# A change to a kernel

A Trainium2 kernel in raw Bass. Each change is traced through the code before it is run; then its result is given, and at the end why.

## The inputs

The reference program's inputs, by name, type and shape:

~~~text
x: float32 [16, 128, 1024]
ctx_4096: float32 [16, 128, 1024]
g_xattn: float32 [1]
g_ffn: float32 [1]
L0_xattn_weight: float32 [128, 128, 3]
L0_ffn_gate_w: float32 [1024, 8]
L0_ffn_up_w: float32 [1024, 2048]
L0_ffn_down_w: float32 [2048, 1024]
L0_ffn_fc1_w: float32 [1024, 512]
L0_ffn_fc2_w: float32 [512, 1024]
L0_ffn_expert_w: float32 [512, 512]
L0_ffn_ln_gamma: float32 [1024]
L0_ffn_ln_beta: float32 [1024]
~~~

## The kernel

This version passes the check below. Parts that the changes do not touch are left out, as marked.

~~~python
from contextlib import ExitStack
import concourse.bass as bass
from concourse import mybir
ALU = mybir.AluOpType
ACT = mybir.ActivationFunctionType
AX = mybir.AxisListType
F32 = mybir.dt.float32
F16 = mybir.dt.float16
BF16 = mybir.dt.bfloat16
I32 = mybir.dt.int32
RMAX = bass.bass_isa.ReduceOp.max
RADD = bass.bass_isa.ReduceOp.add
P = 128
# ... lines 14 to 19 left out
WX, WG, WF1, WUP, W2E, WDN = range(6)
LO, HI = 0, 1
def flamingo_block(nc, x, ctx, g_xattn, g_ffn, w_xattn, w_gate, w_up, w_down, w_fc1, w_fc2,
                   w_expert, ln_gamma, ln_beta, out):
    B, C, T = x.shape
    INT = w_up.shape[1]
    LAT = w_fc1.shape[1]
    NE = w_gate.shape[1]
    KB = T // P
    IT = INT // P
    LT = LAT // P
    BB = 4
    NB = B // BB
    TOK = BB * C
    UT = LT + IT
    HALF = T // 2
    G = 3
    NR = 4
    CH = T // 32
    UIN = 16 * G * G
    with ExitStack() as es:
# ... lines 41 to 44 left out
        def sem(name):
            return es.enter_context(nc.semaphore(name))
        pair_dram = nc.dram_tensor("pair_scratch", (UT, P, 2 * KB * P), F16, kind="Internal").ap()
        side_dram = nc.dram_tensor("side_scratch", (B * T + 2,), F32, kind="Internal").ap()
# ... lines 49 to 55 stand in the diff
        w2_raw = sb("w2", [P, LT, T], F32)
        w2 = w2_raw[:, :, :].bitcast(F16).rearrange("p l (s h) -> p l s h", s=2)
        gate = sb("gate", [P, KB, 2 * NE], F16)
        wx = sb("wx", [P, G, 2, P], F16)
        xT_f = sb("xT", [P, KB * TOK], F32)
# ... lines 61 to 68 left out
        lgb = sb("lgb", [P, LT * TOK + 2 * T], F32)
# ... lines 70 to 72 left out
        bet = lgb[:, LT * TOK + T:]
# ... lines 74 to 77 left out
        home = sb("home", [P, BB, T], F32)
# ... lines 79 to 81 left out
        hi_tmp = work[:, 1, :].bitcast(F16).rearrange("p (b h) -> p b h", b=2)
        y = sb("y", [P, T], F32)
        scr_a = sb("scr", [P, T], F32)
        sides_a = sb("sides", [P, T + 2], F32)
        side_a = sb("sim_side", [P, T + 2], F32)
        squares = [y[:, :].bitcast(BF16), sides_a[:, 0:T].bitcast(BF16)]
# ... lines 88 to 91 left out
        scr = [scr_a[:, :], spare[3][:, 0:T]]
# ... lines 93 to 97 left out
        sim_self = [ring_f[:, 3, :], bet]
# ... lines 99 to 110 left out
        amx = sb("amx", [P, 8], F32)
        fro = sb("fro", [P, LT + IT], F32)
        amr = sb("amr", [P, 8], F32)
        wexp = sb("wexp", [P, 8], I32)
        wsc = sb("wsc", [P, 8], F32)
# ... lines 116 to 122 left out
        LX, L1, LY = range(3)
# ... lines 124 to 141 left out
        dnraw_in = [sem(f"dnraw_in{k}") for k in range(IT)]
# ... lines 143 to 149 left out
        ring_in = [sem(f"ring_in{k}") for k in range(NR)]
        stg_out = [sem(f"stg_out{k}") for k in range(NR)]
# ... lines 152 to 154 left out
        amax_rdy, amax_all = sem("amax_rdy"), sem("amax_all")
        scale_rdy = sem("scale_rdy")
# ... lines 157 to 159 left out
        eT_done, eT_rdy = sem("eT_done"), sem("eT_rdy")
        w2_done, w2_out, w2_rdy = sem("w2_done"), sem("w2_out"), sem("w2_rdy")
# ... lines 162 to 168 stand in the diff
        pads_rdy = sem("pads_rdy")
        sums_done, s0_rdy, nrm_rdy, simo_rdy = sem("sums_done"), sem("s0_rdy"), sem("nrm_rdy"), sem("simo_rdy")
        var_rdy = [sem(f"var_rdy{k}") for k in range(3)]
# ... lines 172 to 178 stand in the diff
        relu_rdy, sq_hid, h_hi, h_rdy = sem("relu_rdy"), sem("sq_hid"), sem("h_hi"), sem("h_rdy")
        l_hi, l_rdy = sem("l_hi"), sem("l_rdy")
        gate_done, rw_rdy = sem("gate_done"), sem("rw_rdy")
        s_done, r_done, s_evac, r_evac = sem("s_done"), sem("r_done"), sem("s_evac"), sem("r_evac")
# ... lines 183 to 202 stand in the diff
            def ahead(value):
                return value if isinstance(value, int) else sp.snap(sp.to_reg(value))
# ... lines 205 to 220 left out
            def unfold_into(j):
                for g in range(G):
                    for k in range(G):
                        p0 = (k - P * g) % G
                        c0 = (P * g + p0) // G
                        num = (P - p0 + G - 1) // G
                        sp.dma_start(U[j % 2][p0:p0 + G * (num - 1) + 1:G, g, :, :],
                                     fp[j][c0:c0 + num, :, k:k + T]).then_inc(u_in[j % 2], 16)
            def sims_into(q, b):
                side = side_dram[bass.ds(q * T + 1, T + 1)].rearrange("(a t) -> a t", a=1)
                same = self_dram[bass.ds(q * T, T)].rearrange("(a t) -> a t", a=1)
                sp.dma_start(sim_side[b][:, 0:T + 1], side.broadcast_to([P, T + 1])).then_inc(sim_in[b], 16)
                sp.dma_start(sim_self[b], same.broadcast_to([P, T])).then_inc(sim_in[b], 16)
            def phase_a_loads(m, j):
# ... lines 235 to 237 left out
                rows, combined, hidden = ahead(32 * (m + 1)), ahead(q), ahead(IT * m)
                sp.wait_ge(f_rdy, f_count)
                sp.wait_ge(pads_rdy, pad_count)
                if j > 0:
                    sp.wait_ge(p_done, used)
                else:
                    sp.wait_ge(up_done, used)
# ... lines 245 to 251 stand in the diff
                if 1 <= j < BB - 1:
                    sp.wait_ge(home_rdy, BB * m + j)
                    load_x(m, j + 1, (j + 1) % 2)
            def first_unfold(j):
                sp.wait_ge(f_rdy, j + 1)
                sp.wait_ge(pads_rdy, 1)
                if j >= 2:
                    sp.wait_ge(p_done, 2 * (j - 1))
# ... lines 260 to 262 left out
            def first_sims(j):
                b = j % 2
# ... lines 265 to 271 stand in the diff
                sims_into(j, b)
            def up_half(n, phase_a, first=False):
                m = n + 1
                for t in range(UT):
                    if t == 0:
                        sp.wait_ge(p_done, 2 * BB * m)
                    if t == G:
                        sp.wait_ge(rs_rdy[L1], BB * m)
                    if t >= NR:
                        sp.wait_ge(up_done, UT * n + t - NR + 1)
                    if first and t < LT:
                        sp.wait_ge(fc1_out[t], 16)
                    elif first:
# ... lines 285 to 295 stand in the diff
                            load_ctx(m, 0)
                            sp.wait_ge(home_rdy, BB * m - 1)
                            load_x(m, 0, 0)
                            if not first:
# ... lines 300 to 311 stand in the diff
            sp.dma_start(g_col[:, 1:2], g_ffn.rearrange("(a b) -> a b", a=1).broadcast_to([P, 1]))\
                .then_inc(g_in, 16)
# ... lines 314 to 330 left out
            first_sims(0)
            first_sims(1)
# ... lines 333 to 345 stand in the diff
                up_half(n, True)
                for j in range(BB):
                    phase_a_loads(n + 1, j)
            up_half(NB - 1, False)
            sp.wait_ge(out_done, 16 * B)
        @block.gpsimd
        def _(pool):
            def products(m, j):
                q = BB * m + j
                pool.wait_ge(ctx_in, 16 * (q - BB + 1))
                if j > 0:
                    pool.wait_ge(prod_used, 2 * q - 1)
                else:
                    pool.wait_ge(u_in[0], UIN * (q - 2))
                pool.tensor_tensor(sides_a[:, 0:T - 1], scr[0][:, 0:T - 1], scr[0][:, 1:T], ALU.mult)
                pool.memset(sides_a[:, T - 1:T], 0.0)
                pool.drain().then_inc(prod1, 1)
                pool.tensor_tensor(scr[0], scr[0], scr[0], ALU.mult).then_inc(prod0, 1)
# ... lines 364 to 366 left out
            def pads(m):
                pool.wait_ge(part_rdy, m + 1)
                pad(0)
                pool.drain().then_inc(pads_rdy, 1)
            def finish(n, j):
# ... lines 372 to 374 left out
                pool.tensor_tensor(y[:, :], y[:, :], home[:, j, :], ALU.add)
                pool.drain().then_inc(y_fin, 1)
            def keep(m, j):
# ... lines 378 to 388 stand in the diff
            pool.memset(fold[:, :], 0.0)
# ... lines 390 to 403 left out
            for j in range(BB):
# ... lines 405 to 410 left out
                if j == 2:
                    pool.wait_ge(amax_rdy, 1)
                    pool.partition_all_reduce(amr[:, WX:WG + 1], amx[:, WX:WG + 1], P, RMAX)\
# ... lines 414 to 446 stand in the diff
                    if phase_a:
                        keep(n + 1, j)
            up_half(0, first=True)
            down_half(0, True)
            with pool.Fori(1, NB - 1) as n:
                up_half(n)
# ... lines 453 to 455 left out
        def _(act):
            def std(k, q):
                act.wait_ge(var_rdy[k], q + 1)
# ... lines 459 to 462 left out
            def f_pairs(m, j):
# ... lines 464 to 466 left out
                act.wait_ge(rs_rdy[LX], q + 1)
# ... lines 468 to 476 left out
                act.activation(scr[b], x_buf[j] if first else work[:, j % 2, :], ACT.Identity,
                               bias=rs[:, LX, 1:2] if not first else rs_x[:, 1, j:j + 1],
                               scale=rs[:, LX, 0:1] if not first else rs_x[:, 0, j:j + 1])
                act.drain()
                act.activation(fp[j if first else 0][:, 0, 1:T + 1], scr[b], ACT.Copy).then_inc(f_hi, 1)
            def x1_normal(m, j):
                first = isinstance(m, int) and m == 0
                q = BB * m + j
                act.wait_ge(rs_rdy[L1], q + 1)
                act.activation(scr[j % 2 if first else 0], x_buf[j] if first else work[:, j % 2, :],
                               ACT.Identity, bias=rs[:, L1, 1:2], scale=rs[:, L1, 0:1]).then_inc(xn_rdy, 1)
            def xt_his(m, j, h):
                bank = psM[:, :] if isinstance(m, int) and m == 0 else psP[:, h, :]
                act.wait_ge(tr_done, 2 * (BB * m + j) + h + 1)
                act.activation(xT[:, 4 * h:4 * h + 4, 0, P * j:P * j + P],
                               bank.rearrange("p (k t) -> p k t", k=4), ACT.Copy).then_inc(xt_hi, 1)
            def finish(n, j):
                q = BB * n + j
                std(LY, q)
                act.wait_ge(rs_rdy[LY], q + 1)
                act.activation(y[:, :], y[:, :], ACT.Identity, bias=rs[:, LY, 1:2],
                               scale=rs[:, LY, 0:1]).then_inc(y_nrm, 1)
# ... lines 499 to 501 left out
            def take_s(n, j, phase_a):
                act.wait_ge(s_done, BB * n + j + 1)
                if not (isinstance(n, int) and BB * n + j == 0):
                    act.wait_ge(out_done, 16 * (BB * n + j))
                act.activation(y[:, :], psS[:, :], ACT.Copy, scale=c_s).then_inc(s_evac, 1)
            def up_half(n, phase_a, first=False):
                m = n + 1
                for t in range(UT):
                    if first and t < NR:
                        for it in range(NR * t, NR * t + NR):
                            tile_hi(it)
                            if it > 0:
                                tile_out(it - 1)
                        if t == NR - 1:
                            tile_out(IT - 1)
                    if first and t == LT + 8:
                        for k in range(NR):
                            act.wait_ge(stg_out[k], 16 * (IT // NR))
                    act.wait_ge(up_done, UT * n + t + 1)
                    bank = up_bank[t % NR]
                    if t < LT:
                        act.activation(lat[:, t, 0, :], bank, ACT.Copy, scale=2.0 ** LAT_SHIFT)\
                            .then_inc(l_hi, 1)
                    else:
                        i = IT * n + t - LT
                        buf = hbuf[:, t % 2, :]
                        if t >= LT + 2:
                            act.wait_ge(h_rdy, i - 1)
                        act.activation(buf, bank, ACT.Relu, scale=2.0 ** HID_SHIFT).then_inc(relu_rdy, 1)
                        act.wait_ge(sq_hid, i + 1)
                        act.activation(hT[:, t - LT, 0, :], buf, ACT.Copy).then_inc(h_hi, 1)
                    if phase_a and t == SUMS_T + 1:
# ... lines 534 to 561 stand in the diff
                    act.wait_ge(stg_out[it % NR], 16 * (it // NR))
                act.activation(staging[:, it % NR, 0, :, :], up_raw[:, :, P * it:P * it + P], ACT.Copy,
                               scale=wsc[:, WUP:WUP + 1]).then_inc(stg_hi, 1)
            def tile_out(it):
                act.wait_ge(stg_rdy, it + 1)
                act.dma_start(pair_dram[LT + it], staging[:, it % NR].rearrange("p s k i -> p (s k i)"))\
                    .then_inc(stg_out[it % NR], 16)
            def down_half(n, phase_a):
# ... lines 570 to 585 left out
            def load_up(k):
                act.dma_start(up_raw[:, k, :], w_up[k * P:(k + 1) * P, :]).then_inc(upraw_in[k], 16)
            def up_squares(k):
                n = UP_ORDER.index(k)
                act.wait_ge(upraw_in[k], 16)
                if n >= 2:
                    act.wait_ge(sq_used, n - 1)
                elif n == 1:
                    act.wait_ge(u_in[0], UIN)
                act.activation(squares[n % 2], up_raw[:, k, :], ACT.Square).then_inc(sq_rdy, 1)
            def w2_evac(l):
                act.wait_ge(w2_done, l + 1)
                if l == 2:
# ... lines 599 to 604 stand in the diff
                act.wait_ge(prod1, j + 1)
                act.activation(ctx_first[:, j, :], ctx_first[:, j, :], ACT.Square).then_inc(prod0, 1)
                if j == 0:
                    act.wait_ge(var_rdy[LX], BB)
                    act.activation(sd_x[:, 1, :], sd_x[:, 0, :], ACT.Sqrt).then_inc(std_rdy[LX], BB)
                f_pairs(0, j)
                if j == 1:
                    for k in range(LT):
                        act.wait_ge(eT_done, k + 1)
                        act.activation(ET[:, k, :], up_bank[k], ACT.Copy).then_inc(eT_rdy, 1)
                if j == 2:
                    act.wait_ge(scale_rdy, 1)
                    act.wait_ge(wxT_done, 1)
                    act.activation(wx[:, :, 0, :], psM[:, 0:G * P].rearrange("p (g o) -> p g o", g=G), ACT.Copy,
                                   scale=wsc[:, WX:WX + 1]).then_inc(wx_hi, 1)
                    act.activation(gate[:, :, 0:NE], gate_raw, ACT.Copy, scale=wsc[:, WG:WG + 1])\
                        .then_inc(gate_hi, 1)
# ... lines 622 to 628 stand in the diff
            norms(0)
            act.wait_ge(scale_rdy, 2)
            act.wait_ge(part_rdy, 1)
            for t in range(LT):
                act.activation(fc1_staging[:, t, 0], fc1_raw[:, :, P * t:P * t + P], ACT.Copy,
                               scale=wsc[:, WF1:WF1 + 1]).then_inc(fc1_hi, 1)
            for t in range(LT):
# ... lines 636 to 644 stand in the diff
                std(L1, j)
                x1_normal(0, j)
# ... lines 647 to 662 stand in the diff
                act.wait_ge(u_in[b], 2 * UIN)
            act.wait_ge(home_rdy, BB)
            up_half(0, True, first=True)
            down_half(0, True)
            with act.Fori(1, NB - 1) as n:
                up_half(n, True)
                down_half(n, True)
            up_half(NB - 1, False)
            down_half(NB - 1, False)
        @block.vector
        def _(dve):
            def stats(k, src, mvk, sdk):
# ... lines 675 to 679 left out
                dve.tensor_scalar(sdk[:, 0:1], mvk[:, 1:2], LN_EPS, None, ALU.add).then_inc(var_rdy[k], 1)
            def scale_bias(k, q, scale, mvk, sdk, rsk):
# ... lines 682 to 693 left out
                dve.drain().then_inc(rs_rdy[k], 1)
# ... lines 695 to 697 left out
            def sum_products(m, j, which):
                first = isinstance(m, int) and m == 0
                q = BB * m + j
                if which == 1:
                    dve.wait_ge(prod1, q + 1)
                    if j == 0 and not (isinstance(m, int) and m <= 1):
                        dve.wait_ge(out_done, 16 * BB * (m - 1))
                    src = prod_first[j % 2] if first else sides_a[:, 0:T]
                else:
                    dve.wait_ge(prod0, q + 1)
                    src = ctx_first[:, j, :] if first else scr[0]
                dve.transpose(y[:, :], src).then_inc(prod_used, 1)
                dve.drain()
                dve.tensor_reduce(part[:, which, CH * j:CH * j + CH],
                                  y[:, :].rearrange("p (c a) -> p c a", a=32), AX.X, ALU.add)
                if which == 0 and j == BB - 1:
                    dve.drain().then_inc(part_rdy, 1)
                else:
                    dve.drain()
# ... lines 717 to 742 left out
            def f_los(m, j):
                first = isinstance(m, int) and m == 0
                f, pair = (scr[j % 2], fp[j]) if first else (scr[0], fp[0])
# ... lines 746 to 748 left out
            def combine(m, j):
# ... lines 750 to 757 left out
                for h in range(2):
                    t0 = HALF * h
                    dve.wait_ge(p_done, 2 * q + h + 1)
                    xh = xr[:, t0:t0 + HALF]
                    left, right = scr[b][:, 0:HALF], scr[b][:, HALF:T]
                    same = sim_self[b][:, t0:t0 + HALF]
                    dve.scalar_tensor_tensor(out=left, in0=psP[:, 0, :], scalar=c_x,
                                             in1=sim_side[b][:, t0:t0 + HALF], op0=ALU.mult, op1=ALU.mult)
                    dve.scalar_tensor_tensor(out=same, in0=psP[:, 1, :], scalar=c_x, in1=same,
                                             op0=ALU.mult, op1=ALU.mult)
                    dve.scalar_tensor_tensor(out=right, in0=psP[:, 2, :], scalar=c_x,
# ... lines 769 to 781 stand in the diff
                normalise(LX, BB * m + j, work[:, j % 2, :], 2.0 ** LOG_ACT)
            def x_stats_first():
                for j in range(BB):
                    dve.wait_ge(x_in[j] if j < 2 else x_tail_in[j - 2], 16)
                    for h in range(2):
                        dve.bn_stats(st_x[:, j, h, :], x_buf[j][:, HALF * h:HALF * h + HALF])
# ... lines 788 to 793 left out
                dve.drain().then_inc(var_rdy[LX], BB)
# ... lines 795 to 808 left out
                dve.drain().then_inc(rs_rdy[LX], BB)
            def xt_los(m, j, halves=(0, 1)):
                for h in halves:
                    bank = psM[:, :] if isinstance(m, int) and m == 0 else psP[:, h, :]
                    dve.wait_ge(xt_hi, 2 * (BB * m + j) + h + 1)
                    dst = xT[:, 4 * h:4 * h + 4, :, P * j:P * j + P]
                    dve.tensor_tensor(dst[:, :, 1, :], bank.rearrange("p (k t) -> p k t", k=4),
                                      dst[:, :, 0, :], ALU.subtract).then_inc(xt_rdy, 1)
# ... lines 817 to 825 left out
            def take_r(n, j):
# ... lines 827 to 829 left out
                dve.scalar_tensor_tensor(out=y[:, :], in0=psR[:, :], scalar=rw[:, j:j + 1], in1=y[:, :],
                                         op0=ALU.mult, op1=ALU.add).then_inc(r_evac, 1)
# ... lines 832 to 834 left out
            def routing(n):
# ... lines 836 to 839 left out
                dve.tensor_tensor(lg[:, :, :], lg[:, :, :], lgp[:, :, 1, :], ALU.add)
# ... lines 841 to 844 left out
                dve.tensor_tensor(rw[:, :], top[:, :, 0], top[:, :, 1], ALU.add)
# ... lines 846 to 857 stand in the diff
                                         scalar=wsc[:, WUP:WUP + 1], in1=staging[:, it % NR, 0, :, :],
                                         op0=ALU.mult, op1=ALU.subtract).then_inc(stg_rdy, 1)
            def norm_scale(k, c0, c1, turn):
                dve.tensor_reduce(amx[:, k:k + 1], fro[:, c0:c1], AX.X, ALU.add)
                dve.drain().then_inc(amax_rdy, 1)
                dve.wait_ge(amax_all, turn)
                pow2(k, k + 1, amr[:, k:k + 1], 2.0 ** -24, 63.5)
            def up_half(n, phase_a, first=False):
                m = n + 1
                for t in range(UT):
                    bank = up_bank[t % NR]
                    if first and t < NR:
                        for it in range(NR * t, NR * t + NR):
                            tile_lo(it)
                    if t < LT:
                        dve.wait_ge(l_hi, LT * n + t + 1)
                        dve.scalar_tensor_tensor(out=lat[:, t, 1, :], in0=bank, scalar=2.0 ** LAT_SHIFT,
                                                 in1=lat[:, t, 0, :], op0=ALU.mult, op1=ALU.subtract)\
                            .then_inc(up_evac, 1)
                    else:
                        i = IT * n + t - LT
                        dve.wait_ge(relu_rdy, i + 1)
                        dve.scalar_tensor_tensor(out=hbuf[:, t % 2, :], in0=bank, scalar=0.0,
# ... lines 881 to 890 stand in the diff
                                          ALU.subtract).then_inc(h_rdy, 1)
                    if phase_a and t == SUMS_T + 1:
                        cosines(m)
                    if phase_a and t == LNX_T:
                        x_stats(m, 0)
                    if first and t == SCALE_T:
                        dve.wait_ge(dn_sq, IT)
                        norm_scale(WDN, LT, LT + IT, 4)
                        dve.tensor_scalar(coef[:, 4:5], wp[:, WUP:WUP + 1], wp[:, WUP:WUP + 1],
                                          wp[:, WDN:WDN + 1], ALU.mult, ALU.mult)
# ... lines 901 to 909 stand in the diff
                for j in range(BB):
                    if phase_a:
# ... lines 912 to 914 left out
                    if phase_a:
# ... lines 916 to 923 left out
            for j in range(BB):
                sum_products(0, j, 1)
                if j == 0:
# ... lines 927 to 929 left out
                    dve.drain().then_inc(amax_rdy, 1)
                sum_products(0, j, 0)
                if j == 1:
                    dve.wait_ge(amax_all, 1)
                    pow2(WX, WG + 1, amr[:, WX:WG + 1], 2.0 ** -23, 0.0)
                    dve.drain().then_inc(scale_rdy, 1)
# ... lines 936 to 940 left out
            dve.scalar_tensor_tensor(out=wx[:, :, 1, :], in0=psM[:, 0:G * P].rearrange("p (g o) -> p g o", g=G),
                                     scalar=wsc[:, WX:WX + 1], in1=wx[:, :, 0, :], op0=ALU.mult,
                                     op1=ALU.subtract).then_inc(wx_rdy, 1)
# ... lines 944 to 948 left out
            dve.wait_ge(amax_all, 2)
            pow2(WF1, WF1 + 1, amr[:, WF1:WF1 + 1], 2.0 ** -24, 63.5)
            dve.drain().then_inc(scale_rdy, 1)
            for t in range(LT):
                dve.wait_ge(fc1_hi, t + 1)
                dve.scalar_tensor_tensor(out=fc1_staging[:, t, 1], in0=fc1_raw[:, :, P * t:P * t + P],
                                         scalar=wsc[:, WF1:WF1 + 1], in1=fc1_staging[:, t, 0],
                                         op0=ALU.mult, op1=ALU.subtract).then_inc(fc1_rdy, 1)
# ... lines 957 to 965 left out
            dve.drain().then_inc(scale_rdy, 1)
            xt_los(0, BB - 1)
            dve.wait_ge(w2_sq, LT)
# ... lines 969 to 973 left out
            dve.drain().then_inc(scale_rdy, 1)
# ... lines 975 to 982 left out
        def _(pe):
# ... lines 984 to 990 left out
            def xattn(m, j, h):
# ... lines 992 to 994 left out
                if h == 1:
                    pe.wait_ge(comb, 2 * q + 1)
                elif first:
                    pe.wait_ge(u_in[b], UIN * (j // 2 + 1))
                    if j > 0:
                        pe.wait_ge(comb, 2 * j)
# ... lines 1001 to 1008 left out
                mm.then_inc(p_done, 1)
# ... lines 1010 to 1026 left out
            def up_half(n, phase_a):
                m = n + 1
                pe.wait_ge(xt_rdy, 2 * BB * m)
                for t in range(UT):
                    pe.wait_ge(ring_in[t % NR], 16 * (n * (UT // NR) + t // NR + 1))
                    if t >= NR:
                        pe.wait_ge(up_evac, UT * n + t - NR + 1)
                    elif not (isinstance(n, int) and n == 0):
                        pe.wait_ge(s_evac if t < 2 else r_evac, BB * n)
                    for k in range(KB):
                        for a, b in ((0, 0), (0, 1), (1, 0)):
                            mm = pe.matmul(up_bank[t % NR], ring[:, t % NR, a, k, :], xT[:, k, b, :],
                                           start=(k == 0 and a == 0 and b == 0),
                                           stop=(k == KB - 1 and a == 1))
                    mm.then_inc(up_done, 1)
                    if phase_a and t == SUMS_T:
                        if not (isinstance(n, int) and n == 0):
                            pe.wait_ge(rw_rdy, n)
                        quadrant_sums(m)
                if phase_a:
                    pe.wait_ge(simo_rdy, m + 1)
                for j in range(BB):
                    c0 = 128 + 2 * NE * j
                    for k in range(KB):
                        pe.matmul(psM[:, c0:c0 + 2 * NE], xT[:, k, 0, P * j:P * j + P], gate[:, k, :],
                                  start=(k == 0), stop=False, skip_group_check=True)
# ... lines 1053 to 1060 stand in the diff
                                           dn[:, i, b, HALF * h:HALF * h + HALF],
                                           start=(i == 0 and a == 0 and b == HI),
                                           stop=(i == IT - 1 and a == 1))
                return mm
            def routed(j):
                for l in range(LT):
                    for a, b in ((0, HI), (0, LO), (1, HI)):
                        for h in range(2):
                            mm = pe.matmul(psR[:, HALF * h:HALF * h + HALF], lat[:, l, a, P * j:P * j + P],
                                           w2[:, l, b, HALF * h:HALF * h + HALF],
                                           start=(l == 0 and a == 0 and b == HI),
                                           stop=(l == LT - 1 and a == 1))
                return mm
            def down_half(n, phase_a, first=False):
                m = n + 1
                for j in range(BB):
                    q = BB * n + j
                    if j == 0:
# ... lines 1079 to 1094 stand in the diff
                    if phase_a:
                        turn(m, j)
# ... lines 1097 to 1118 left out
            def column_norms(k):
                n = UP_ORDER.index(k)
                pe.wait_ge(sq_rdy, n + 1)
                if n == 0:
                    pe.wait_ge(w2_out, LT)
                for b in range(4):
                    mm = pe.matmul(up_bank[b], ones_b[:, :], squares[n % 2][:, 512 * b:512 * b + 512],
                                   start=(n == 0), stop=(n == KB - 1), skip_group_check=True)
                mm.then_inc(sq_used, 1)
# ... lines 1128 to 1135 left out
            for j in range(BB):
                for k in UP_SQ[j]:
                    column_norms(k)
                if j < BB - 1:
                    xattn(0, j + 1, 0)
# ... lines 1141 to 1146 stand in the diff
            up_half(0, True)
            down_half(0, True, first=True)
            with pe.Fori(1, NB - 1) as n:
                up_half(n, True)
                down_half(n, True)
            up_half(NB - 1, False)
# ... lines 1153 to 1170 left out
~~~

## The check

Each version is built for the chip and then run in the instruction-level simulator with its race detector on. The run must end, and the outputs must be finite and agree with the reference within bounds. A version can fail by a data race, a semaphore race, a deadlock, NaN or inf, wrong values, a read of memory that it has not written, or a refusal by the build. The simulator fills memory that was never written with NaN and refuses most reads of bytes that still belong to an earlier tile. The race detector takes semaphore waits and drains, with what follows from them, as order. Queue order serves between TensorE's matmuls and transposes, except in the row-tile case below; on another engine it does not order a compute instruction's write after an earlier compute instruction's read, whatever the distance. It also counts as data races, when nothing orders them, two engines on one PSUM bank and 32-partition quadrant, reads included; two matmuls from different row tiles of one tiling mode into one bank and quadrant; and two Pool instructions in which different Q7 cores both read or both write the same 16 partitions, the cores being counted from each operand's start partition. A wait on an engine's compute instruction covers its earlier compute instructions. Most reads of SBUF or PSUM bytes last written under another tensor's name are refused, padding included.

## Change 1, to the kernel above

~~~diff
--- before.py
+++ after.py
@@ -49,7 +49,6 @@
         self_dram = nc.dram_tensor("self_scratch", (B * T,), F32, kind="Internal").ap()
         big = sb("big", [P, IT * T], F32)
         up_raw = big[:, :].rearrange("p (k i) -> p k i", k=KB)
-        dn_raw = big[:, :].rearrange("p (c h) -> p c h", c=IT)
         dn = big[:, :].bitcast(F16).rearrange("p (c s h) -> p c s h", c=IT, s=2)
         fc2_raw = big[:, 0:LT * T].rearrange("p (m h) -> p m h", m=LT)
         fc1_raw = big[:, (KB - 2) * INT:].rearrange("p (k l) -> p k l", k=KB)
@@ -162,7 +161,9 @@
         fc1_hi, fc1_rdy, w2_sq, dn_sq = sem("fc1_hi"), sem("fc1_rdy"), sem("w2_sq"), sem("dn_sq")
         sq_rdy, sq_used, norms_read = sem("sq_rdy"), sem("sq_used"), sem("norms_read")
         stg_hi, stg_rdy = sem("stg_hi"), sem("stg_rdy")
-        pair_hi, pair_lo, pair_rdy = sem("pair_hi"), sem("pair_lo"), sem("pair_rdy")
+        w2_hi, w2_lo = sem("w2_hi"), sem("w2_lo")
+        dn_hi = sem("dn_hi")
+        dn_rdy = [sem(f"dn_rdy{k}") for k in range(2)]
         prod1, prod0 = sem("prod1"), sem("prod0")
         prod_used = sem("prod_used")
         part_rdy = sem("part_rdy")
@@ -172,7 +173,7 @@
         std_rdy = [sem(f"std_rdy{k}") for k in range(3)]
         rs_rdy = [sem(f"rs_rdy{k}") for k in range(3)]
         f_hi, f_rdy = sem("f_hi"), sem("f_rdy")
-        p_done, comb = sem("p_done"), sem("comb")
+        p_done, comb, left_sum = sem("p_done"), sem("comb"), sem("left_sum")
         xn_rdy, tr_done, xt_hi, xt_rdy = sem("xn_rdy"), sem("tr_done"), sem("xt_hi"), sem("xt_rdy")
         home_rdy = sem("home_rdy")
         up_done, up_evac = sem("up_done"), sem("up_evac")
@@ -183,20 +184,23 @@
         y_nrm, y_fin = sem("y_nrm"), sem("y_fin")
         SIM_T = 2
         UP_ORDER = [2, 3, 4, 5, 6, 7, 0, 1]
-        UP_SQ = ((), (2, 3, 4), (5, 6, 7), (0, 1))
+        UP_SQ = ((), (3,), (5, 6), (0, 1))
+        UP_SQ_MID = ((2,), (4,), (7,), ())
         SUMS_T = 16
         LNX_T = 18
-        DN_ORDER = list(range(0, IT, 2)) + list(range(1, IT, 2))
-        DLOAD_T, DSQ_T = NR, 6
-        PAIRS_AT = {4: (0, 2), 5: (2, 4), 14: (4, 6), 15: (6, 8), 16: (8, 11), 17: (11, 14),
-                    18: (14, 17), 19: (17, 20)}
-        SCALE_T = 14
+        W2_SPLIT = {4: (0, 2), 5: (2, 4)}
+        DN_LOAD = {4: (0, 2), 5: (2, 5), 6: (5, 8), 7: (8, 11), 8: (11, 14), 9: (14, 16)}
+        DN_SQUARE = {t + 2: c for t, c in DN_LOAD.items()}
+        SCALE_T = 12
+        DN_SPLIT = {13: (0, 2), 14: (2, 4), 15: (4, 6), 16: (6, 9), 17: (9, 12), 18: (12, 14), 19: (14, 16)}
+        SIM_STEP = 3
         S_CUTS = (9, 12)
-        def pair_chunk(c):
-            if c < LT:
-                return w2_raw[:, c, :], w2[:, c], W2E
-            d = DN_ORDER[c - LT]
-            return dn_raw[:, d, :], dn[:, d], WDN
+        def sim_tile(first, j):
+            return NR + SIM_STEP * j if first else SIM_T + 4 * j
+        def dn_raw(c):
+            if c < IT - 2:
+                return big[:, (c + 2) * T:(c + 3) * T]
+            return lgb[:, LT * TOK + (c - IT + 2) * T:LT * TOK + (c - IT + 3) * T]
         block = es.enter_context(nc.Block())
         @block.sync
         def _(sp):
@@ -245,7 +249,7 @@
                 unfold_into(0)
                 sp.wait_ge(simrow_out, rows)
                 if j > 0:
-                    sp.wait_ge(rs_rdy[L1], combined)
+                    sp.wait_ge(var_rdy[L1], combined)
                 else:
                     sp.wait_ge(h_rdy, hidden)
                 sims_into(q, 0)
@@ -265,7 +269,7 @@
                 sp.wait_ge(simrow_out, 32)
                 sp.wait_ge(edge_out, 16)
                 if j >= 2:
-                    sp.wait_ge(rs_rdy[L1], j - 1)
+                    sp.wait_ge(var_rdy[L1], j - 1)
                 if j == 0:
                     sp.wait_ge(wxT_done, 1)
                     sp.wait_ge(gate_w_rdy, 1)
@@ -285,11 +289,6 @@
                         sp.wait_ge(stg_out[t % NR], 16 * ((t - LT) // NR + 1))
                     sp.dma_start(ring_f[:, t % NR, :].bitcast(F16), pair_dram[t])\
                         .then_inc(ring_in[t % NR], 16)
-                    if first and DLOAD_T <= t < DLOAD_T + IT // 2:
-                        for c in DN_ORDER[2 * (t - DLOAD_T):2 * (t - DLOAD_T) + 2]:
-                            sp.wait_ge(stg_rdy, IT // 2 if c % 2 == 0 else IT)
-                            sp.dma_start(dn_raw[:, c, :], w_down[P * c:P * c + P, :])\
-                                .then_inc(dnraw_in[c], 16)
                     if phase_a:
                         if t == NR - 1:
                             sp.wait_ge(tr_done, 2 * BB * m)
@@ -300,12 +299,12 @@
                                 sp.wait_ge(home_rdy, BB * m)
                                 load_x(m, 1, 1)
                         for j in range(1, BB):
-                            if t == 4 * j + 5:
+                            if t == sim_tile(first, j) + (2 if first else 3):
                                 load_ctx(m, j)
                 if phase_a:
                     store_sims(m)
                     if first:
-                        sp.wait_ge(pair_rdy, LT + IT)
+                        sp.wait_ge(dn_sq, IT)
                         load_x(m, 1, 1)
             sp.dma_start(g_col[:, 0:1], g_xattn.rearrange("(a b) -> a b", a=1).broadcast_to([P, 1]))\
                 .then_inc(g_in, 16)
@@ -333,13 +332,13 @@
             for j in range(2, BB):
                 first_unfold(j)
                 first_sims(j)
-            sp.wait_ge(p_done, 2 * BB)
-            sp.wait_ge(rs_rdy[L1], BB)
+            up_half(0, True, first=True)
+            for k in range(2):
+                sp.wait_ge(dn_rdy[k], IT // 2)
             sp.dma_start(gam, ln_gamma.rearrange("(a h) -> a h", a=1).broadcast_to([P, T]))\
                 .then_inc(gb_in, 16)
             sp.dma_start(bet, ln_beta.rearrange("(a h) -> a h", a=1).broadcast_to([P, T]))\
                 .then_inc(gb_in, 16)
-            up_half(0, True, first=True)
             for j in range(BB):
                 phase_a_loads(1, j)
             with sp.Fori(1, NB - 1) as n:
@@ -378,11 +377,17 @@
                 pool.wait_ge(rs_rdy[L1], BB * m + j + 1)
                 pool.wait_ge(xn_rdy, BB * m + j + 1)
                 pool.tensor_tensor(home[:, j, :], work[:, j % 2, :], bet, ALU.add).then_inc(home_rdy, 1)
-            def move_his(c0, c1):
-                for c in range(c0, c1):
-                    pool.wait_ge(pair_lo, c + 1)
-                    pool.tensor_scalar(pair_chunk(c)[1][:, HI, :], hi_tmp[:, c % 2, :], 1.0, 1.0, ALU.mult,
-                                       ALU.mult).then_inc(pair_rdy, 1)
+            def dn_lo(c):
+                pool.wait_ge(dn_hi, c + 1)
+                pool.tensor_scalar(dn_raw(c), dn_raw(c), wsc[:, WDN:WDN + 1], 1.0, ALU.mult, ALU.mult)
+                pool.drain()
+                pool.tensor_tensor(dn[:, c, LO, :], dn_raw(c), dn[:, c, HI, :], ALU.subtract)\
+                    .then_inc(dn_rdy[1], 1)
+            def move_w2():
+                for l in range(LT):
+                    pool.wait_ge(w2_lo, l + 1)
+                    pool.tensor_scalar(w2[:, l, HI, :], hi_tmp[:, l % 2, :], 1.0, 1.0, ALU.mult,
+                                       ALU.mult).then_inc(w2_rdy, 1)
             pool.memset(zeros[:, :], 0.0)
             pool.memset(ident[:, :], 0.0)
             pool.memset(ones_b[:, :], 1.0)
@@ -414,33 +419,43 @@
                         .then_inc(amax_all, 1)
             pool.wait_ge(amax_rdy, 2)
             pool.partition_all_reduce(amr[:, WF1:WF1 + 1], amx[:, WF1:WF1 + 1], P, RADD).then_inc(amax_all, 1)
-            for j in range(BB):
+            def keep_first(j):
                 if j == 2:
                     pool.wait_ge(w2_done, LT)
                 pool.wait_ge(xn_rdy, j + 1)
                 pool.tensor_scalar(home[:, j, :], x_buf[j], 1.0, 1.0, ALU.mult, ALU.mult)\
                     .then_inc(home_rdy, 1)
+            for j in range(BB):
+                for h in range(2):
+                    pool.wait_ge(comb, 2 * j + h + 1)
+                    left, same = scr[j % 2][:, 0:HALF], sim_self[j % 2][:, HALF * h:HALF * h + HALF]
+                    pool.tensor_tensor(left, left, same, ALU.add).then_inc(left_sum, 1)
+                    if j > 0 and h == 0:
+                        keep_first(j - 1)
+            keep_first(BB - 1)
             pool.wait_ge(amax_rdy, 3)
             pool.partition_all_reduce(amr[:, W2E:W2E + 1], amx[:, W2E:W2E + 1], P, RADD).then_inc(amax_all, 1)
             def up_half(n, first=False):
+                for j in range(BB):
+                    products(n + 1, j)
+                    if first and j == 0:
+                        move_w2()
                 if first:
+                    pool.wait_ge(amax_rdy, 4)
+                    pool.partition_all_reduce(amr[:, WDN:WDN + 1], amx[:, WDN:WDN + 1], P, RADD)\
+                        .then_inc(amax_all, 1)
+                    for c in range(1, 4, 2):
+                        dn_lo(c)
+                pads(n + 1)
+                if first:
+                    for c in range(5, IT, 2):
+                        dn_lo(c)
                     pool.wait_ge(gb_in, 32)
                     pool.tensor_scalar(gam, gam, th[:, 1:2], 1.0, ALU.mult, ALU.mult)
                     pool.tensor_scalar(bet, bet, th[:, 1:2], 1.0, ALU.mult, ALU.mult)
                     pool.drain()
-                for j in range(BB):
-                    products(n + 1, j)
-                    if first and j == 0:
-                        move_his(0, LT)
-                    if first and j <= 1:
-                        for k in range(2 * j, 2 * j + 2):
-                            pool.tensor_tensor(home[:, k, :], home[:, k, :], bet, ALU.add)
-                if first:
-                    pool.wait_ge(amax_rdy, 4)
-                    pool.partition_all_reduce(amr[:, WDN:WDN + 1], amx[:, WDN:WDN + 1], P, RADD)\
-                        .then_inc(amax_all, 1)
-                    move_his(LT, LT + IT)
-                pads(n + 1)
+                    for k in range(BB):
+                        pool.tensor_tensor(home[:, k, :], home[:, k, :], bet, ALU.add)
             def down_half(n, phase_a):
                 for j in range(BB):
                     finish(n, j)
@@ -534,28 +549,32 @@
                         norms(m)
                     if phase_a and t == LNX_T:
                         std(LX, BB * m)
-                    if first and DSQ_T <= t < DSQ_T + IT // 2:
-                        if t == DSQ_T:
-                            act.wait_ge(pair_rdy, LT)
-                        for c in range(2 * (t - DSQ_T), 2 * (t - DSQ_T) + 2):
-                            act.wait_ge(dnraw_in[DN_ORDER[c]], 16)
-                            act.activation(hi_tmp[:, 0, :].bitcast(BF16), dn_raw[:, DN_ORDER[c], :], ACT.Square,
+                    if first:
+                        for c in range(*DN_LOAD.get(t, (0, 0))):
+                            act.dma_start(dn_raw(c), w_down[P * c:P * c + P, :]).then_inc(dnraw_in[c], 16)
+                        for l in range(*W2_SPLIT.get(t, (0, 0))):
+                            w2_split_hi(l)
+                        for c in range(*DN_SQUARE.get(t, (0, 0))):
+                            if c == 0:
+                                act.wait_ge(w2_rdy, LT)
+                            act.wait_ge(dnraw_in[c], 16)
+                            act.activation(hi_tmp[:, 0, :].bitcast(BF16), dn_raw(c), ACT.Square,
                                            accum_out=fro[:, LT + c:LT + c + 1])
                             act.drain().then_inc(dn_sq, 1)
-                    if first and t in PAIRS_AT:
-                        for c in range(*PAIRS_AT[t]):
-                            chunk_hi(c)
-            def chunk_hi(c):
-                raw, _, k = pair_chunk(c)
-                act.wait_ge(scale_rdy, 4 if c < LT else 5)
+                        for c in range(*DN_SPLIT.get(t, (0, 0))):
+                            dn_split_hi(c)
+            def w2_split_hi(l):
+                act.wait_ge(scale_rdy, 4)
+                if l >= 2:
+                    act.wait_ge(w2_rdy, l - 1)
+                act.activation(hi_tmp[:, l % 2, :], w2_raw[:, l, :], ACT.Copy, scale=wsc[:, W2E:W2E + 1])\
+                    .then_inc(w2_hi, 1)
+            def dn_split_hi(c):
+                act.wait_ge(scale_rdy, 5)
                 if c >= 2:
-                    act.wait_ge(pair_rdy, c - 1)
-                else:
-                    act.wait_ge(home_rdy, BB)
-                if c == LT:
-                    act.wait_ge(dn_sq, IT)
-                act.activation(hi_tmp[:, c % 2, :], raw, ACT.Copy, scale=wsc[:, k:k + 1])\
-                    .then_inc(pair_hi, 1)
+                    act.wait_ge(dn_rdy[c % 2], c // 2)
+                act.activation(dn[:, c, HI, :], dn_raw(c), ACT.Copy, scale=wsc[:, WDN:WDN + 1])\
+                    .then_inc(dn_hi, 1)
             def tile_hi(it):
                 act.wait_ge(scale_rdy, 3)
                 if it >= NR:
@@ -599,6 +618,9 @@
                     act.wait_ge(part_rdy, 1)
                 act.activation(w2_raw[:, l, :], (psS if l % 2 == 0 else psR)[:, :], ACT.Copy)\
                     .then_inc(w2_out, 1)
+            def w2_squares(l):
+                act.activation(squares[0][:, 0:T], w2_raw[:, l, :], ACT.Square, accum_out=fro[:, l:l + 1])
+                act.drain().then_inc(w2_sq, 1)
             act.wait_ge(g_in, 32)
             act.activation(th[:, :], g_col[:, :], ACT.Tanh).then_inc(tanh_rdy, 1)
             for j in range(BB):
@@ -622,7 +644,7 @@
                     act.wait_ge(f1_in, 16)
                     act.activation(fc1_junk, fc1_raw, ACT.Square, accum_out=amx[:, WF1:WF1 + 1])\
                         .then_inc(amax_rdy, 1)
-            for k in UP_ORDER[0:4]:
+            for k in UP_ORDER[0:2]:
                 load_up(k)
             w2_evac(0)
             w2_evac(1)
@@ -636,9 +658,11 @@
                 act.wait_ge(fc1_rdy, t + 1)
                 act.dma_start(pair_dram[t], fc1_staging[:, t].rearrange("p s k i -> p (s k i)"))\
                     .then_inc(fc1_out[t], 16)
-            for k in UP_ORDER[4:6]:
+            w2_evac(2)
+            for l in range(3):
+                w2_squares(l)
+            for k in UP_ORDER[2:4]:
                 load_up(k)
-            w2_evac(2)
             for j in range(BB):
                 for k in UP_SQ[j]:
                     up_squares(k)
@@ -647,16 +671,19 @@
                 if j == 0:
                     for t in range(LT):
                         act.wait_ge(fc1_out[t], 16)
-                xt_his(0, j, 0)
-                xt_his(0, j, 1)
                 if j == 0:
                     w2_evac(3)
+                    w2_squares(3)
+                xt_his(0, j, 0)
+                if j == 0:
+                    for k in UP_ORDER[4:6]:
+                        load_up(k)
+                for k in UP_SQ_MID[j]:
+                    up_squares(k)
+                xt_his(0, j, 1)
+                if j == 1:
                     for k in UP_ORDER[6:8]:
                         load_up(k)
-                    for l in range(LT):
-                        act.activation(squares[0][:, 0:T], w2_raw[:, l, :], ACT.Square,
-                                       accum_out=fro[:, l:l + 1])
-                        act.drain().then_inc(w2_sq, 1)
             act.wait_ge(tr_done, 2 * BB)
             act.wait_ge(rs_rdy[L1], BB)
             for b in range(2):
@@ -769,13 +796,16 @@
                                              in1=sim_side[b][:, t0 + 1:t0 + HALF + 1], op0=ALU.mult,
                                              op1=ALU.mult)
                     dve.drain().then_inc(comb, 1)
-                    dve.tensor_tensor(left, left, same, ALU.add)
+                    if not first:
+                        dve.tensor_tensor(left, left, same, ALU.add)
                     dve.tensor_tensor(xh, xh, right, ALU.add)
+                    if first and j > 0:
+                        xt_los(0, j - 1, (h,))
                     dve.drain()
+                    if first:
+                        dve.wait_ge(left_sum, 2 * j + h + 1)
                     dve.tensor_tensor(xh, xh, left, ALU.add)
                     dve.drain()
-                    if first and j > 0:
-                        xt_los(0, j - 1, (h,))
                 normalise(L1, q, xr, 2.0 ** LOG_ACT)
             def x_stats(m, j):
                 dve.wait_ge(x_in[j % 2], (2 * m + j // 2) * 16)
@@ -846,12 +876,16 @@
                 dve.drain()
                 dve.tensor_scalar(rw[:, :], rw[:, :], c_r, None, ALU.mult)
                 dve.drain()
-            def chunk_lo(c):
-                raw, pair, k = pair_chunk(c)
-                dve.wait_ge(pair_hi, c + 1)
-                dve.scalar_tensor_tensor(out=pair[:, LO, :], in0=raw, scalar=wsc[:, k:k + 1],
-                                         in1=hi_tmp[:, c % 2, :], op0=ALU.mult, op1=ALU.subtract)\
-                    .then_inc(pair_lo, 1)
+            def w2_split_lo(l):
+                dve.wait_ge(w2_hi, l + 1)
+                dve.scalar_tensor_tensor(out=w2[:, l, LO, :], in0=w2_raw[:, l, :], scalar=wsc[:, W2E:W2E + 1],
+                                         in1=hi_tmp[:, l % 2, :], op0=ALU.mult, op1=ALU.subtract)\
+                    .then_inc(w2_lo, 1)
+            def dn_lo(c):
+                dve.wait_ge(dn_hi, c + 1)
+                dve.scalar_tensor_tensor(out=dn[:, c, LO, :], in0=dn_raw(c), scalar=wsc[:, WDN:WDN + 1],
+                                         in1=dn[:, c, HI, :], op0=ALU.mult, op1=ALU.subtract)\
+                    .then_inc(dn_rdy[0], 1)
             def tile_lo(it):
                 dve.wait_ge(stg_hi, it + 1)
                 dve.scalar_tensor_tensor(out=staging[:, it % NR, 1, :, :], in0=up_raw[:, :, P * it:P * it + P],
@@ -881,10 +915,9 @@
                                                  in1=hbuf[:, t % 2, :], op0=ALU.max, op1=ALU.mult)
                         dve.drain().then_inc(up_evac, 1)
                         dve.drain().then_inc(sq_hid, 1)
-                    if phase_a and t >= SIM_T and (t - SIM_T) % 4 == 0 and (t - SIM_T) // 4 < BB:
-                        sum_products(m, (t - SIM_T) // 4, 1)
-                    if phase_a and t >= SIM_T and (t - SIM_T) % 4 == 1 and (t - SIM_T) // 4 < BB:
-                        sum_products(m, (t - SIM_T) // 4, 0)
+                    for j in range(BB if phase_a else 0):
+                        if t in (sim_tile(first, j), sim_tile(first, j) + 1):
+                            sum_products(m, j, 1 if t == sim_tile(first, j) else 0)
                     if t >= LT:
                         dve.wait_ge(h_hi, i + 1)
                         dve.tensor_tensor(hT[:, t - LT, 1, :], hbuf[:, t % 2, :], hT[:, t - LT, 0, :],
@@ -901,9 +934,12 @@
                         dve.drain()
                         dve.tensor_scalar(c_s, coef[:, 4:5], 2.0 ** -17, None, ALU.mult)
                         dve.drain().then_inc(scale_rdy, 1)
-                    if first and t in PAIRS_AT:
-                        for c in range(*PAIRS_AT[t]):
-                            chunk_lo(c)
+                    if first:
+                        for l in range(*W2_SPLIT.get(t, (0, 0))):
+                            w2_split_lo(l)
+                        for c in range(*DN_SPLIT.get(t, (0, 0))):
+                            if c % 2 == 0:
+                                dn_lo(c)
                 routing(n)
             def down_half(n, phase_a):
                 m = n + 1
@@ -1053,8 +1089,10 @@
                         mm = pe.matmul(psM[:, c0:c0 + NE], xT[:, k, 1, P * j:P * j + P], gate[:, k, 0:NE],
                                        start=False, stop=(k == KB - 1), skip_group_check=True)
                 mm.then_inc(gate_done, 1)
-            def shared(j, i0, i1):
+            def shared(j, i0, i1, first=False):
                 for i in range(i0, i1):
+                    if first:
+                        pe.wait_ge(dn_rdy[i % 2], i // 2 + 1)
                     for a, b in ((0, HI), (0, LO), (1, HI)):
                         for h in range(2):
                             mm = pe.matmul(psS[:, HALF * h:HALF * h + HALF], hT[:, i, a, P * j:P * j + P],
@@ -1079,16 +1117,16 @@
                         pe.wait_ge(up_evac, UT * (n + 1))
                         pe.wait_ge(h_rdy, IT * (n + 1))
                         if first:
-                            pe.wait_ge(pair_rdy, LT + IT)
+                            pe.wait_ge(w2_rdy, LT)
                     else:
                         pe.wait_ge(s_evac, q)
-                    shared(j, 0, S_CUTS[0])
+                    shared(j, 0, S_CUTS[0], first and j == 0)
                     if phase_a:
                         xattn(m, j, 0)
-                    shared(j, *S_CUTS)
+                    shared(j, *S_CUTS, first and j == 0)
                     if phase_a:
                         xattn(m, j, 1)
-                    shared(j, S_CUTS[1], IT).then_inc(s_done, 1)
+                    shared(j, S_CUTS[1], IT, first and j == 0).then_inc(s_done, 1)
                     if j > 0:
                         pe.wait_ge(r_evac, q)
                     routed(j).then_inc(r_done, 1)
@@ -1141,6 +1179,8 @@
                 turn_first(j, 0)
                 if j < BB - 1:
                     xattn(0, j + 1, 1)
+                for k in UP_SQ_MID[j]:
+                    column_norms(k)
                 turn_first(j, 1)
             pe.wait_ge(gate_w_rdy, 1)
             pe.wait_ge(norms_read, 1)
~~~

### Trace

**Step 1. Inventory, in diff order.**
- `dn_raw` stops being a view of `big`. It becomes a function: `big` chunk c+2 for c<14, the `gam`/`bet` columns of `lgb` for c=14,15.
- The `pair_*` semaphores go; `w2_hi`, `w2_lo`, `dn_hi`, `dn_rdy[2]`, `left_sum` come.
- Schedule tables: `UP_SQ_MID`, `W2_SPLIT`, `DN_LOAD`, `DN_SQUARE`, `DN_SPLIT`, `SCALE_T=12`, `sim_tile`.
- SP: sims reload waits on `var_rdy[L1]`; w_down loads leave; `load_ctx` tiles move; `load_x(m,1,1)` waits `dn_sq`; gam/bet load after the first `up_half`.
- Pool: `dn_lo` for odd c, `move_w2`, the left+same sum, later bet scaling.
- Act: w_down DMAs, splits, earlier w2 squares, reordered `load_up`.
- DVE: `left_sum` wait, `xt_los` earlier, `dn_lo` for even c.
- PE: waits on `dn_rdy` per chunk; `column_norms` between the transposes.

Sizes from the tables: IT=16, LT=4, UT=20, T=1024, KB=8, NR=4.

**Step 2. Do the w_down DMAs overwrite live `up_raw`?** At t=4 Act issues `act.dma_start(dn_raw(c), ...)` with no wait beside it. At t=3 Act ran `tile_out(IT - 1)`, which waits `stg_rdy` 16. Every `tile_lo` is then complete, and each waited for its `stg_hi`. All readers of `up_raw` precede t=4. That wait replaces SP's removed `stg_rdy` waits.

**Step 3. The last two raw chunks.** `dn_raw(15)` is `bet`, also `sim_self[1]`, loaded at t=9. Act passed `act.wait_ge(rs_rdy[L1], BB)` before `up_half`. DVE reaches that count only after `left_sum` 8, so Pool's and DVE's uses are over. `lat` ends at `LT * TOK`, so it does not overlap. Later, SP waits both `dn_rdy` at 8 before loading gam and bet, so the readers of chunks 14 and 15 are done.

**Step 4. Shifted overlap of `dn` and `dn_raw`.** `dn[:, c]` occupies chunk c, which is `dn_raw(c-2)`.
- c=0,1: chunks 0 and 1 hold no raw w_down data.
- c=2: waits `dn_rdy[0]` 1, DVE's `dn_lo(0)`, the last reader of `dn_raw(0)`.
- c=3: waits `dn_rdy[1]` 1, Pool's `dn_lo(1)`.
- c=8: `dn_rdy[0]` 4, after lows 0,2,4,6.
- c=15: `dn_rdy[1]` 7, after lows 1 to 13.

The low write of c follows `dn_hi` c+1, hence the same wait. Pool's in-place scaling of `dn_raw(c)` comes after Act has read it, and a `drain` stands before the subtract. The value is raw·scale − hi, as on DVE. Pool's operands are SBUF only and start at one partition. The `wsc[:, WDN]` value is ordered through `scale_rdy` 5 and `dn_hi`.

**Step 5. `hi_tmp` and w2.** `w2_split_hi(2)` waits `w2_rdy` 1 before reusing slot 0. The first `DN_SQUARE` trip, t=6, waits `w2_rdy` 4 before writing `hi_tmp[:, 0]`; each square ends in a drain. `load_x(m, 1, 1)` waits `dn_sq` 16, after the last writer of `work[:, 1]`. The removed `home_rdy` wait in `chunk_hi` is covered by `act.wait_ge(home_rdy, BB)` ahead of `up_half`.

**Step 6. Can the scale tile hang?** DVE at t=12 waits `dn_sq` 16; Act supplies c=14,15 at t=11. Then DVE waits `amax_all` 4 from Pool, which must first finish `products(1, 3)`.
- That needs `prod_used` 13: eight from the prelude, 9 and 10 at t=4,5, 11 and 12 at t=7,8, 13 at t=10. Met.
- It needs `ctx_in` 64, from SP's t=15 (13+2). SP there waits `up_done` 12, PE tile 11, whose bank was released by `up_evac` of tile 7. Met.

The body of `load_ctx` is left out; if it awaits the previous product, that was used at t=11. No cycle appears.

**Step 7. First trips of w2.** At t=4 DVE waits `prod1` from `products(1,0)`, whose context SP loads at t=3. Then `w2_split_lo(0),(1)` run, Pool's `move_w2` follows, and Act's t=5 splits proceed. Pool reaches `products(1,1)` after `w2_lo` 4 at DVE t=5; DVE needs that product at t=7.

**Step 8. Splits against `pads`.** Pool runs `dn_lo(1)`, `dn_lo(3)`, then `pads(1)`, which awaits `part_rdy` 2. DVE supplies it at t=14 in `sum_products(1,3,0)`; before that it needs Act's c=0, `relu_rdy` and `h_hi`, and `prod1` and `prod0` of `products(1,3)`, which Pool runs before `dn_lo(1)`. Act c=5 at t=15 waits `dn_rdy[1]` 2, given by `dn_lo(3)`, ahead of `pads`. Act c=7 waits for `dn_lo(5)`, after `pads`. PE's quadrant sums at t=16 follow. At Act t=16, c=8 waits DVE's `dn_lo(6)`, which needs only c=6. Last trip: t=19, c=14,15, closed by DVE and Pool.

**Step 9. `left_sum`.** DVE drains into `comb`; Pool waits `2*j+h+1`, adds into `left`, increments. DVE waits the same count before `xh + left`, so the next half cannot rewrite `left` early. `keep_first(j-1)` between halves waits only `xn_rdy` j, which precedes. The reload on `var_rdy[L1]` j−1 comes from statistics after that addition, so it covers Pool too.

**Step 10. Prelude order of PE, Act and DVE.** j=0: PE issues `xattn(0,1,0)`, `turn_first(0,0)`, `xattn(0,1,1)`, `column_norms(2)`, `turn_first(0,1)`. Act's order is `w2_evac(3)`, `xt_his(0,0,0)`, `up_squares(2)`, `xt_his(0,0,1)`, matching. `w2_out` 4 is met before `column_norms(2)`. DVE's `xt_los(0,0,(0,))` needs only the first transpose. The square order is 2; 3,4; 5,6,7; 0,1, equal to `UP_ORDER`. n=5 waits `sq_used` 4, from PE's chunk 5 at j=2. Last, n=7 waits 6. Loads 6,7 overwrite `fc1_raw` after all `fc1_rdy`; loads 0,1 come later than before.

**Step 11. Early w2 squares in `y`.** They follow `act.wait_ge(part_rdy, 1)`, and `part_rdy` closes DVE's last printed prelude use of `y`. The next Act writer follows a drain.

**Step 12. Removed SP waits before `up_half`.** Inside, t=0 waits `p_done` 8 and t=3 waits `rs_rdy[L1]` 4. Slot 3 is `sim_self[0]`, guarded. What else shares slots 0 to 2 is left out.

**Step 13. PE and Pool tails.** `shared` waits `dn_rdy[i % 2]` at i//2+1; each low implies its high. Chunks for j>0 follow on PE. `routed` has `w2_rdy` 4. Pool's unscaled homes get bet after `gb_in` 32; SP's route there needs no Pool step after `dn_lo(15)`. Whether a drain lies between the home additions and the read in `finish` is in lines left out.

**Step 14. Weighing.** No fault survives on the printed lines. The riskiest access is the high half written over `dn_raw(c-2)`, closed by `act.wait_ge(dn_rdy[c % 2], c // 2)`. What remains is hidden aliasing of ring slots 0 to 2, and `finish`. The forecast is a pass.

Verdict before the run: it passes the check (chance of passing: 84 in 100).

### Result

The version failed with a data race.

~~~text
RaceCondition: Single-core race (core 0)
READ(w2) without proper synchronization with prior op WRITE(w2) which is Activation instruction #43, but this READ is only synchronized with Activation instructions through #41.
Prior Instruction I-1046 : ACT Activation wait:S[w2_done]>=4 out=[dt.float32@w2_set+3072:[[4096, 128], [1, 1024]]] in=[dt.float32@psR_set:[[1024, 128], [1, 1024]], 0, 1, 0] func=ActivationFunctionType.Copy  update:S[w2_out]++1
Current Instruction I-1047 : ACT Activation out=[dt.bfloat16@y_set:[[2048, 128], [1, 1024]], dt.float32@fro_set+3:[[20, 128], [1, 1]]] in=[dt.float32@w2_set+3072:[[4096, 128], [1, 1024]], 0, 1, 0] func=ActivationFunctionType.Square 
~~~

## Trying a fix

The message concerns two ScalarE instructions. I-1046 is `w2_evac(3)`: it waits `w2_done` 4 and copies `psR` to `w2` at offset 3072, that is `w2_raw[:, 3, :]`. I-1047 is the square in `w2_squares(3)`, reading those bytes and accumulating into `fro` column 3. The write is Activation #43, while waits and drains cover only through #41. The change set this off by placing `w2_squares(3)` directly after `w2_evac(3)`; formerly the squares of 0, 1 and 2, each closed by a drain, stood between. Queue order does not order this read. The repair must complete the copy before the square. In the earlier trip, `w2_squares(2)` follows the drains of squares 0 and 1, so `w2_evac(2)` is covered. One drain between the `w2_evac(3)` and `w2_squares(3)` calls is therefore enough.

~~~diff
--- before.py
+++ after.py
@@ -674,4 +674,5 @@
                 if j == 0:
                     w2_evac(3)
+                    act.drain()
                     w2_squares(3)
                 xt_his(0, j, 0)
~~~

The drain finishes the copy into `w2_raw[:, 3, :]` before the square reads it. It adds no semaphore count, storage or cross-engine wait; `w2_done` 4 is already awaited there, so no cycle arises. The main risk is a later fault the race hid: the shifted `dn` chunks, left-out aliases of the ring or `lgb`, or the home additions before `finish`, which likely drains before reading `home`. The printed counts agree, so a pass is favoured moderately. Chance of passing: 69 in 100.

The patched version passed the check.

The run confirms that the one drain cures the race and that the version then meets the whole check; it was not run on a chip. The order it adds is within Act alone: the square now starts after the copy and the Act compute before it are complete. An Act wait on `w2_out` 4 there would serve too. The forecast's "likely drains" was a guess at left-out lines of `finish`; the pass does not show what they hold.

## Why change 1 failed

The rule, as the check and the message show it, is that queue order on an engine other than TensorE does not order a read after an earlier write; a drain, or a wait that covers the write, must stand between.

Chunks 0 and 1 need no drain of their own. They were evacuated before the fc1 activations, and Act's later waits on `fc1_rdy` cover those writes. Before the change, the drains ending squares 0, 1 and 2 protected the l = 3 read.

Chip harm is not settled. The Trainium skill's VectorE page measures stale same-engine reads, including a ScalarE accumulator used as the next `scale`, and its ScalarE page says that back-to-back ACTIVATEs overlap by about 93 ns. Those are other cases than this one, in which a 1024-element square follows the copy that writes its input.

The trace in hindsight. Step 10 lists Act's order at j=0 as "`w2_evac(3)`, `xt_his(0,0,0)`, `up_squares(2)`, `xt_his(0,0,1)`". It leaves out `w2_squares(3)`, which the diff prints directly under `w2_evac(3)`. That step matched the order of work against PE and never compared neighbouring Act instructions by address.

Step 11 did visit the w2 squares, but only for their output in `y`: "The next Act writer follows a drain" says nothing about the input `w2_raw[:, l, :]`. Step 14's "No fault survives on the printed lines" is therefore false. Step 9 has a smaller slip: `keep_first(2)` waits for `w2_done` as well as `xn_rdy`, so "waits only" is wrong for it, though the failure does not come from there.

The printed code showed otherwise. `w2_evac` ends in `.then_inc(w2_out, 1)`, which Act does not wait on before the square, and `w2_squares` drains only after its activation. Counting drains between the write and the read of the two chunks that are squared soon after their evacuation gives two for l = 2 and none for l = 3. The old loop, removed in the same hunk, gave three for l = 3; the patched version gives one.

To carry over. When a change splits a loop whose iterations end in drains, recount for each iteration the drains, or waits that cover the write, between its read and the same engine's write of those bytes. A drain at the end of a helper protects only what follows it, so it does not protect that call's own read of bytes written just before the call.
